# A change to a kernel

A Trainium2 kernel in raw Bass. Each change is traced through the code before it is run; then its result is given, and at the end why.

## The inputs

The reference program's inputs, by name, type and shape:

~~~text
L0_attn_x: float32 [16, 256, 128]
L0_attn_W: float32 [128, 384]
L0_attn_b: float32 [384]
L0_ffn_gamma_light: float32 [128]
L0_ffn_wq_light: float32 [128, 512]
L0_ffn_wkv_light: float32 [128, 1024]
L0_ffn_wo_light: float32 [512, 128]
L0_ffn_q_routing_token: float32 [128]
L0_ffn_kv_routing_token: float32 [128]
L0_ffn_gamma_heavy: float32 [128]
L0_ffn_wq_heavy: float32 [128, 512]
L0_ffn_wkv_heavy: float32 [1024, 128]
L0_ffn_wo_heavy: float32 [512, 128]
L0_c: float32 [16, 128]
L0_wmod: float32 [128, 768]
~~~

## The kernel

This version passes the check below. Parts that the changes do not touch are left out, as marked.

~~~python
from contextlib import ExitStack
import numpy as np
import concourse.bass as bass
from concourse import mybir
from concourse.alu_op_type import AluOpType as ALU
ACT = mybir.ActivationFunctionType
AX = mybir.AxisListType
F32 = mybir.dt.float32
F32R = mybir.dt.float32r
P = 128
B, N, D = 16, 256, 128
C = N // P
HEADS, DH = 8, 64
HID = HEADS * DH
NQ = 128
K_Q, K_KV = NQ * 9 / 8, float(N)
CD_ITERS = 50
LN_EPS = 1e-5
MASKED = -9.0e15
ATTN_SCALE = float(D) ** -0.5
HEAD_SCALE = float(DH) ** -0.5
PAIRS = B // 2
def at_least(eng, sem, value):
    if isinstance(value, int) and value <= 0:
# ... lines 25 to 35 stand in the diff
    stages, extra = phase
    for t in range(first, end):
        for lag, f in stages:
            if 0 <= t - lag < units * PAIRS:
                f(*divmod(t - lag, units))
        if extra is not None:
            extra(*divmod(t, units))
def loop(eng, phase, units, pairs):
    stages, extra = phase
    with eng.Fori(*pairs) as p:
        for k in range(units):
            for lag, f in stages:
# ... lines 48 to 59 stand in the diff
    for t in range(H_AT, H_AT_END):
        steps(phase_h, UNITS_LH, t - H_AT, t - H_AT + 1)
        steps(phase_l, UNITS_LH, t, t + 1)
    steps(phase_h, UNITS_LH, H_AT_END - H_AT, UNITS_LH * LOOP_H[0])
    loop(eng, phase_h, UNITS_LH, LOOP_H)
    steps(phase_h, UNITS_LH, UNITS_LH * LOOP_H[1], H_END)
def is_unit(g, *units):
    return isinstance(g, int) and g in units
def adaln_routed_attention(nc, x, w_attn, b_attn, gamma_l, wq_l, wkv_l, wo_l, q_tok, kv_tok,
                           gamma_h, wq_h, wkv_h, wo_h, c, wmod, out):
    with ExitStack() as ctx:
        def sb(name, shape, dt=F32):
            return ctx.enter_context(nc.sbuf_tensor(name, shape, dt))
        def sem(name):
            return ctx.enter_context(nc.semaphore(name))
        ps = [ctx.enter_context(nc.psum_tensor(f"bank{i}", [P, 512], F32)) for i in range(8)]
        xh_dram = nc.dram_tensor("xh_scratch", [B, P, C * D], F32).ap()
        mod_rows_dram = nc.dram_tensor("mod_rows_scratch", [B, 4, D], F32).ap()
# ... lines 78 to 86 left out
        mod_bc = sb("mod_bc", [P, B, 4, D])
# ... lines 88 to 90 left out
        gam_col = sb("gam_col", [P, 2])
        gam_sc = sb("gam_sc", [P, 2])
        b_col = sb("b_col", [P, 2])
        bq_sc = sb("bq_sc", [P, 1])
        modT = sb("modT", [P, 2, B])
        w_at = sb("w_at", [P, 3 * D])
        wmod_sb = sb("wmod_sb", [P, 6 * D])
        wo_l_sb = sb("wo_l_sb", [P, 4, D])
        wo_h_sb = sb("wo_h_sb", [P, 4, D])
        U_w = [sb(f"U_w_{s}", [P, HEADS, D], F32R) for s in ("hi", "lo")]
        V_w = [sb(f"V_w_{s}", [P, HID], F32R) for s in ("hi", "lo")]
        T_w = sb("T_w", [P, HEADS, D])
        VH_w = [sb(f"VH_w_{s}", [P, HID], F32R) for s in ("hi", "lo")]
# ... lines 104 to 106 left out
        R = 2 * B
# ... lines 108 to 117 left out
        score = sb("score", [R, N])
        left = [sb(f"left{i}", [R, N]) for i in two]
        top8 = [sb(f"top8{i}", [R, 8]) for i in two]
        w1m = sb("w1m", [R, N])
        wsel = sb("wsel", [R, 2, N])
# ... lines 123 to 132 left out
        late = sb
        sb = lambda name, shape, dt=F32: early.enter_context(nc.sbuf_tensor(name, shape, dt))
        wq_raw = sb("wq_raw", [P, 2, HID])
        wkv_raw = sb("wkv_raw", [P, 2 * HID])
        wk_hT = sb("wk_hT", [P, 4, D])
        wv_hT = sb("wv_hT", [P, 4, D])
# ... lines 139 to 182 left out
        xt = [[sb(f"xt{i}{s}", [P, N], F32R) for s in ("hi", "lo")] for i in two]
        U = [[sb(f"U{i}{s}", [P, HEADS, N], F32R) for s in ("hi", "lo")] for i in two]
# ... lines 185 to 193 left out
        G = [sb(f"G{i}", [P, C, NQ]) for i in two]
        GT = [sb(f"GT{i}", [P, C, P]) for i in two]
        xq = [sb(f"xq{i}", [P, NQ]) for i in two]
        rt = [sb(f"rt{i}", [P, D]) for i in two]
        ob = [sb(f"ob{i}", [P, C, D]) for i in two]
# ... lines 199 to 205 stand in the diff
        c_exp, c_den, c_act, cT_ps, cT_sb = sem("c_exp"), sem("c_den"), sem("c_act"), sem("cT_ps"), sem("cT_sb")
        col_ps, row_ps, col_sb, row_sb, gate_done, fix_done = (
            sem("col_ps"), sem("row_ps"), sem("col_sb"), sem("row_sb"), sem("gate_done"), sem("fix_done"))
        w_small, w_ps, w_tr, w_prod, v_scaled, w_hi, w_split = (
            sem("w_small"), sem("w_ps"), sem("w_tr"), sem("w_prod"), sem("v_scaled"), sem("w_hi"), sem("w_split"))
        a = {n: sem("a_" + n) for n in (
# ... lines 212 to 214 left out
        r = {n: sem("r_" + n) for n in (
            "Sd", "Sp", "rows", "smax", "m", "t", "e", "ln", "na", "tf", "sc", "top", "left", "w1", "w", "selp",
            "selT", "cum", "pp", "pos")}
        lt = {n: sem("l_" + n) for n in (
            "xt0", "xt1", "up", "vp", "hi", "lo", "v", "Sp", "mx", "p", "ri", "pn", "PTp", "PT", "Op", "oT", "outp", "fin", "x")}
        hv = {n: sem("h_" + n) for n in (
            "xt0", "xt1", "G", "xqp", "xq", "gtp", "gt", "tp", "thi", "tlo", "vp", "v", "Sp", "mx", "p", "ri", "pn",
# ... lines 222 to 228 stand in the diff
            return k // 4
        W_PIECES = ("wq light", "wk light", "even light", "odd light", "wq heavy", "even heavy", "odd heavy", "wv heavy")
        TRANSPOSED = (0, 1, 4)
        def evacuated(n):
            if n in TRANSPOSED:
                return w_tr, TRANSPOSED.index(n) + 1
# ... lines 235 to 254 stand in the diff
            def load_light(p, k):
                b = 2 * p + k
                at_least(sp, lt["Sp"], 4 * (b - 1))
                sp.dma_start(xt[k][0][:, :].bitcast(F32), XT_hi[:, b, :].bitcast(F32)).then_inc(lt[f"xt{k}"], 16)
                sp.dma_start(xt[k][1][:, :].bitcast(F32), XT_lo[:, b, :].bitcast(F32)).then_inc(lt[f"xt{k}"], 16)
            with sp.Fori(0, PAIRS - 2) as p:
                for k in range(2):
                    keep_rows(p, k)
            sp.wait_ge(w_split, 3)
            sp.wait_ge(a["xlo"], 2)
            for k in range(2):
                load_light(0, k)
            for p in range(PAIRS - 2, PAIRS):
                for k in range(2):
                    keep_rows(p, k)
            sp.wait_ge(a["xlo"], B)
# ... lines 271 to 273 left out
            for k in range(2):
                sp.wait_ge(a[f"xhd{k}"], 16 * PAIRS)
            def load_heavy(p, k):
# ... lines 277 to 279 left out
                if is_unit(b, 0, 1):
                    sp.wait_ge(lt["Sp"], 4 * (B - 1 + b))
                sp.dma_start(xt[k][0][:, :].bitcast(F32), XT_hi[:, b, :].bitcast(F32)).then_inc(hv[f"xt{k}"], 16)
                sp.dma_start(xt[k][1][:, :].bitcast(F32), XT_lo[:, b, :].bitcast(F32)).then_inc(hv[f"xt{k}"], 16)
                sp.dma_start(xh[k][:, :, :].rearrange("p c d -> p (c d)"), xh_dram[b]).then_inc(hv[f"xt{k}"], 16)
            def store(p, k):
                b = 2 * p + k
                sp.wait_ge(hv["ob"], b + 1)
                sp.dma_start(out[b].rearrange("(c p) d -> p c d", p=P), ob[k][:, :, :]).then_inc(hv[f"out{k}"], 16)
# ... lines 289 to 298 left out
            for k in range(2):
                sp.wait_ge(hv[f"out{k}"], 16 * PAIRS)
        @block.gpsimd
        def _(pool):
# ... lines 303 to 316 left out
                               base=0, channel_multiplier=1).then_inc(g_tab, 1)
# ... lines 318 to 326 stand in the diff
                pool.tensor_tensor(X[:, b], X[:, b], ao[k][:, :, :], ALU.add).then_inc(a["x1"], 1)
# ... lines 328 to 330 left out
                pool.tensor_tensor(rs2[k][:, :], ve2[k][:, :], neg_half[:, 0:C], ALU.pow).then_inc(a["rs"], 1)
# ... lines 332 to 339 stand in the diff
                at_least(pool, a["ss"], 2 * (b - 1))
                at_least(pool, a["xh"], 2 * (b - 1))
                pool.tensor_tensor(h2[k][:, :, :], hm[k][:, :, :],
                                   mod_bc[:, b, 2:3, :].broadcast_to([P, C, D]), ALU.add).then_inc(a["h2"], 1)
# ... lines 344 to 353 left out
            def add_light(p, k):
# ... lines 355 to 358 left out
                pool.tensor_tensor(X[:, b, w, :], X[:, b, w, :], tmp[w][:, 0, :], ALU.add).then_inc(lt["x"], 1)
# ... lines 360 to 365 left out
            def add_heavy(p, k):
# ... lines 367 to 371 left out
                pool.tensor_tensor(ob[b_par(k)][:, :, :], X[:, b], tmp[b_par(k)][:, :, :], ALU.add)\
                    .then_inc(hv["ob"], 1)
            run_phases(pool, ([(4, residual), (5, modulate), (4, ln2_rstd), (6, rms)], None),
# ... lines 375 to 377 left out
        def _(act):
# ... lines 379 to 399 stand in the diff
            def ln1(p, k):
                b = 2 * p + k
                if isinstance(b, int):
# ... lines 403 to 420 left out
            def w_evac(p, k):
                n = 2 * p + k - 1
                if isinstance(n, int) and n in TRANSPOSED:
                    act.wait_ge(w_ps, n + 1)
                    dst = (wqT[:, 0], wkT[:, :, :], wqT[:, 1])[TRANSPOSED.index(n)]
                    act.activation(dst, ps[7][:, :].rearrange("p (q d) -> p q d", q=4), ACT.Copy).then_inc(w_tr, 1)
# ... lines 427 to 432 stand in the diff
                act.activation(kT[k][:, :], ps[2][:, N:2 * N], ACT.Identity, bias=b_col[:, 1:2]).then_inc(a["qkT"], 1)
# ... lines 434 to 465 left out
            def u_hi(p, k):
                b, j = 2 * p + k // 4, k % 4
                act.wait_ge(lt["up"], 4 * b + j + 1)
                act.activation(U[b_par(k)][0][:, 2 * j:2 * j + 2, :], ps[7 * (j == 1)][:, :].rearrange("p (h t) -> p h t", h=2),
                               ACT.Copy).then_inc(lt["hi"], 1)
# ... lines 471 to 492 left out
            def cd_act(p, k):
                u = 8 * p + k
                if not isinstance(p, int) or CD_FIRST <= u < CD_FIRST + CD_ITERS:
                    cd_sums(u - CD_FIRST)
                elif u == CD_FIRST + CD_ITERS + 1:
# ... lines 498 to 506 stand in the diff
                act.activation(pt[k % 2][:, :], ps[4 + k % 2][:, :], ACT.Copy).then_inc(lt["PT"], 1)
            def xq_evac(p, k):
# ... lines 509 to 512 left out
                act.activation(xq[b_par(k)][:, :], ps[1][:, 0:NQ], ACT.Copy).then_inc(hv["xq"], 1)
# ... lines 514 to 520 left out
            def t_hi(p, k):
                g, j = 8 * p + k, k % 4
                act.wait_ge(hv["tp"], g + 1)
                act.activation(U[b_par(k)][0][:, 2 * j:2 * j + 2, 0:NQ],
                               ps[0][:, 0:2 * NQ].rearrange("p (h t) -> p h t", h=2), ACT.Copy).then_inc(hv["thi"], 1)
            def exps_h(p, k):
                g = 8 * p + k
                act.wait_ge(hv["mx"], g + 1)
                if is_unit(g, 0, 1, 2, 3):
                    act.wait_ge(lt["PTp"], 8 * PAIRS - 3 + g)
# ... lines 531 to 541 left out
            def pt_evac_h(p, k):
                g = 8 * p + k
                act.wait_ge(hv["PTp"], g + 1)
                if is_unit(g, 0):
                    act.wait_ge(lt["Op"], 8 * PAIRS)
# ... lines 547 to 553 left out
        def _(pe):
# ... lines 555 to 568 left out
            pe.wait_ge(w_at_in, 16)
            def w_piece(p, k):
# ... lines 571 to 573 left out
                if n == 0:
                    pe.wait_ge(col_sb, 2)
                    pe.wait_ge(wl_in, 32)
                else:
                    pe.wait_ge(*evacuated(n - 1))
                if n == 4:
                    pe.wait_ge(wh_in, 80)
# ... lines 581 to 602 left out
            def query_key(p, k):
# ... lines 604 to 607 left out
                pe.matmul(ps[2][:, N:2 * N], w_at[:, D:2 * D], hT[k][:, :], start=True, stop=True).then_inc(a["qkp"], 1)
# ... lines 609 to 669 left out
            def project_v(p, k):
# ... lines 671 to 673 left out
                if w == 0:
                    pe.wait_ge(lt["lo"], 4 * b + 2)
# ... lines 676 to 680 left out
            def scores(p, k):
                g, b, j, par = 8 * p + k, 2 * p + k // 4, k % 4, b_par(k)
                w, half = j // 2, j % 2
                pe.wait_ge(lt["lo"], 4 * b + (2 if j == 0 else 4))
# ... lines 685 to 718 left out
            def out_light(p, k):
# ... lines 720 to 723 left out
                if is_unit(g, 1):
                    pe.wait_ge(a["xlo"], B)
                    pe.wait_ge(wo_in, 32)
                at_least(pe, lt["fin"], 2 * b + w)
                if isinstance(g, int) and g + OUT_LAG >= H_AT:
                    pe.wait_ge(hv["xq"], (g + OUT_LAG - H_AT) // 4 + 1)
                for q in range(4):
                    mm = pe.matmul(ps[1][:, 0:D], oT[w][:, q, :], wo_l_sb[:, q, :], start=(q == 0), stop=(q == 3))
# ... lines 732 to 738 stand in the diff
                        for i in range(C):
# ... lines 740 to 746 stand in the diff
                    pe.matmul(ps[0][:, B:2 * B], ones[:, :], selT[:, 1, 0, 0:B], start=False, stop=True).then_inc(r["cum"], 1)
            def gather(p, k):
# ... lines 749 to 753 left out
                if is_unit(b, 0, 1, 2):
                    pe.wait_ge(lt["fin"], min(2 * B, (H_AT + 4 * b - OUT_LAG) // 2))
                at_least(pe, hv["gt"], b - 1)
                for i in range(C):
                    mm = pe.matmul(ps[1][:, 0:NQ], xh[par][:, i, :], G[par][:, i, :], start=(i == 0), stop=(i == C - 1))
# ... lines 759 to 769 left out
            def project_h(p, k):
# ... lines 771 to 788 left out
            def scores_h(p, k):
                g, b, j, par = 8 * p + k, 2 * p + k // 4, k % 4, b_par(k)
                pe.wait_ge(hv["tlo"], g + 1)
                if is_unit(g, 0):
                    pe.wait_ge(lt["p"], 32 * PAIRS)
# ... lines 794 to 798 left out
            def p_transpose_h(p, k):
                g = 8 * p + k
                pe.wait_ge(hv["pn"], g + 1)
                if is_unit(g, 0):
                    pe.wait_ge(lt["PT"], 8 * PAIRS)
# ... lines 804 to 807 left out
            def values_h(p, k):
# ... lines 809 to 811 left out
                if is_unit(g, 0):
                    pe.wait_ge(lt["oT"], 8 * PAIRS)
# ... lines 814 to 821 left out
            def out_heavy(p, k):
# ... lines 823 to 826 left out
                pe.wait_ge(hv["xq"], min(b + 4, B) if isinstance(b, int) else b + 4)
# ... lines 828 to 833 left out
            def scatter(p, k):
# ... lines 835 to 842 left out
            run_phases(pe, ([(0, h_transpose), (2, value_a), (3, values_a), (1, scores_a), (0, query_key), (6, x_transpose),
                             (2, p_transpose_a)], extra_a),
                       ([(3, scores), (0, project), (OUT_LAG, out_light), (5, p_transpose), (6, values), (0, project_v)],
                        selection),
                       ([(6, values_h), (0, gather), (0, project_vh), (7, g_transpose), (4, p_transpose_h),
                         (0, project_h), (9, out_heavy), (10, scatter), (1, scores_h)], None))
        @block.vector
        def _(dve):
            def mean_var(st, t, mean, ve, three, six, seven, base=0):
                (me, ce), (mo, co) = (st[..., 1], st[..., 2]), (st[..., 4], st[..., 5])
                dve.tensor_tensor(t[0], me, mo, ALU.add).then_inc(three, 1)
                dve.tensor_tensor(t[1], me, mo, ALU.subtract).then_inc(three, 1)
                dve.tensor_tensor(t[2], ce, co, ALU.add).then_inc(three, 1)
                dve.wait_ge(three, 3 * base + 3)
                dve.tensor_scalar(mean, t[0], 0.5, None, ALU.mult).then_inc(six, 1)
                dve.scalar_tensor_tensor(t[3], t[1], 0.25, t[1], ALU.mult, ALU.mult).then_inc(six, 1)
                dve.tensor_scalar(t[4], t[2], 1.0 / D, LN_EPS, ALU.mult, ALU.add).then_inc(six, 1)
                dve.wait_ge(six, 3 * base + 3)
                dve.tensor_tensor(ve, t[3], t[4], ALU.add).then_inc(seven, 1)
            def stats1(i):
                dve.wait_ge(x_in[i], 16)
                for b in range(4 * i, 4 * i + 4):
                    for q in range(C):
                        dve.bn_stats(st1[:, b, q, :], X[:, b, q, :]).then_inc(st1_done, 1)
            def mean_var1(n, lo, hi):
                dve.wait_ge(st1_done, C * hi)
                mean_var(st1[:, lo:hi, :, :].rearrange("p b c s -> p (b c) s"), [t1[:, i, C * lo:C * hi] for i in range(5)],
                         mean1[:, C * lo:C * hi], ve1[:, C * lo:C * hi], mv1_sums, mv1_parts, ve1_done, n)
            def neg_mean_rstd(n, lo, hi):
                dve.wait_ge(rs1_done, n + 1)
                dve.scalar_tensor_tensor(nm1[:, C * lo:C * hi], mean1[:, C * lo:C * hi], -1.0, rs1[:, C * lo:C * hi],
                                         ALU.mult, ALU.mult).then_inc(nm1_done, 1)
            dve.wait_ge(c_exp, 1)
            dve.tensor_scalar(c_d[:, :], c_e[:, :], 1.0, None, ALU.add).then_inc(c_den, 1)
            dve.wait_ge(c_den, 1)
            dve.reciprocal(c_r[:, :], c_d[:, :]).then_inc(c_den, 1)
            dve.wait_ge(c_den, 2)
# ... lines 880 to 891 stand in the diff
            dve.tensor_copy(modT[:, 0, :], ps[7][:, 0:B]).then_inc(col_sb, 1)
# ... lines 893 to 899 stand in the diff
            dve.scalar_tensor_tensor(gate_a[:, :, :], gates, -1.0, gates, ALU.mult, ALU.max).then_inc(gate_done, 1)
            dve.tensor_copy(mod_fix[:, 2, :], mod_raw[:, 1, :]).then_inc(fix_done, 1)
            dve.tensor_scalar(mod_fix[:, 1, :], mod_raw[:, 2, :], 1.0, None, ALU.add).then_inc(fix_done, 1)
            dve.wait_ge(gate_done, 2)
            dve.tensor_scalar(gate_m[:, :, :], gate_a[:, :, :], 0.25, None, ALU.max).then_inc(gate_done, 1)
# ... lines 905 to 919 stand in the diff
            dve.wait_ge(g_tab, 5)
            def w_prods(p, k):
                n = 2 * p + k - 1
                if not isinstance(n, int) or not 0 <= n <= len(W_PIECES):
# ... lines 924 to 930 left out
                elif n == 8:
# ... lines 932 to 936 left out
                elif n not in TRANSPOSED:
                    dve.wait_ge(w_ps, n + 1)
                    if n == 7:
                        dve.tensor_scalar(v_big[:, 1, :], ps[7][:, :], gam_col[:, 1:2], None, ALU.mult).then_inc(w_prod, 1)
                    else:
                        dst, j = (big, 0) if n < 4 else (T_w, 1)
                        i = int("odd" in W_PIECES[n])
                        dve.scalar_tensor_tensor(dst[:, i:HEADS:2, :], ps[7][:, :].rearrange("p (h d) -> p h d", h=4),
                                                 gam_sc[:, j:j + 1], gam_bc[:, j:j + 1, :].broadcast_to([P, 4, D]),
                                                 ALU.mult, ALU.mult).then_inc(w_prod, 1)
            def v_evac(p, k):
# ... lines 948 to 950 left out
                dve.tensor_tensor(va[k][:, :, :], ps[3][:, 0:N].rearrange("p (c d) -> p c d", c=C),
                                  bv_bc[:, None, :].broadcast_to([P, C, D]), ALU.add).then_inc(a["v"], 1)
# ... lines 953 to 960 left out
            def mask_max(p, k):
                for i, (s, e) in enumerate(((0, P), (P, 3 * P))):
                    dve.tensor_tensor_reduce(sm[k][:, s:e], ps[4][:, s:e], mask[:, s:e], 1.0, -3.0e38, ALU.add, ALU.max,
                                             mxa[k][:, i:i + 1]).then_inc(a["sm"], 1)
            def neg_max_a(p, k):
# ... lines 966 to 968 left out
                dve.tensor_scalar(nmxa[k][:, :], mxa[k][:, :], -1.0, None, ALU.mult).then_inc(a["nmx"], 1)
            def attn_out(p, k):
# ... lines 971 to 978 stand in the diff
                                             mod_bc[:, b, 0, :], ALU.mult, ALU.mult).then_inc(a["ao"], 1)
# ... lines 980 to 987 left out
            def var_eps(p, k):
# ... lines 989 to 991 left out
                dve.tensor_scalar(ve2[k][:, :], mv2[k][:, :, 1], LN_EPS, None, ALU.add).then_inc(a["ve"], 1)
# ... lines 993 to 1013 left out
            def xhat(p, k):
# ... lines 1015 to 1018 left out
                for i in range(C):
                    dve.tensor_scalar(xhs[k][:, i, :], h2[k][:, i, :], rn[k][:, i:i + 1], float(D) ** 0.5,
                                      ALU.mult, ALU.mult).then_inc(a["xh"], 1)
# ... lines 1022 to 1026 left out
            def score_rows(n):
# ... lines 1028 to 1032 left out
                else:
                    dve.wait_ge(r["Sp"], 1)
                    dve.tensor_copy(s_rows[:, :], ps[6][0:R, 0:N]).then_inc(r["rows"], 1)
# ... lines 1036 to 1041 stand in the diff
            def cd_next(n):
                if is_unit(n, 1):
                    dve.wait_ge(r["smax"], 1)
                dve.wait_ge(r["ln"], n)
                dve.tensor_scalar(cd_na[:, :], cd_ln[:, :], cd_m[:, :], log_k[:, :], ALU.add, ALU.subtract)\
# ... lines 1047 to 1052 left out
            def u_lo(p, k):
                b, j, par = 2 * p + k // 4, k % 4, b_par(k)
                dve.wait_ge(lt["hi"], 4 * b + j + 1)
                dve.tensor_tensor(U[par][1][:, 2 * j:2 * j + 2, :], ps[7 * (j == 1)][:, :].rearrange("p (h t) -> p h t", h=2),
                                  U[par][0][:, 2 * j:2 * j + 2, :].bitcast(F32), ALU.subtract).then_inc(lt["lo"], 1)
# ... lines 1058 to 1062 left out
            def recip(p, k):
                g = 8 * p + k
# ... lines 1065 to 1071 stand in the diff
                at_least(dve, lt["Op"], g - 1)
                dve.tensor_copy(pt[k % 2][:, :], ps[4 + k % 2][:, :]).then_inc(lt["PT"], 1)
            def finish_light(p, k):
# ... lines 1075 to 1079 left out
                dve.tensor_tensor(tmp[w][:, 0, :], ps[1][:, 0:D], mod_bc[:, b, 3, :], ALU.mult).then_inc(lt["fin"], 1)
            def top_round(n):
                src = score if n == 0 else left[(n + 1) % 2]
                if n:
                    dve.wait_ge(r["left"], n)
                dve.max(top8[n % 2][:, :], src[:, :]).then_inc(r["top"], 1)
                dve.wait_ge(r["top"], n + 1)
                dve.match_replace(left[n % 2][:, :], top8[n % 2][:, :], src[:, :], -1.0).then_inc(r["left"], 1)
            def cd_dve(p, k):
                u = 8 * p + k
                if not isinstance(p, int) or CD_FIRST < u < CD_FIRST + CD_ITERS:
                    cd_next(u - CD_FIRST)
                elif u == CD_FIRST + CD_ITERS:
                    dve.wait_ge(r["ln"], CD_ITERS)
                    dve.tensor_scalar(cd_na[:, :], cd_ln[:, :], cd_m[:, :], log_k[:, :], ALU.add, ALU.subtract)\
                        .then_inc(r["na"], 1)
                    dve.wait_ge(r["na"], CD_ITERS)
                    dve.tensor_scalar(cd_t[:, :], s_rows[:, :], cd_na[:, :], 0.0, ALU.subtract, ALU.min).then_inc(r["tf"], 1)
# ... lines 1098 to 1117 stand in the diff
                                      selT[:, 1, :, 0:B], ALU.mult).then_inc(r["pp"], 1)
                    dve.wait_ge(r["pp"], 1)
                    dve.tensor_scalar(pos[:, :, :], pos_p[:, :, :], -1.0, None, ALU.add).then_inc(r["pos"], 1)
            def one_hot(p, k):
# ... lines 1122 to 1124 left out
                if is_unit(b, 0):
                    dve.wait_ge(r["pos"], 1)
                at_least(dve, hv["gtp"], b - 1)
                for i in range(C):
                    dve.tensor_scalar(G[par][:, i, :], iota[:, :], pos[:, i, bass.ds(b, 1)], None, ALU.is_equal)\
                        .then_inc(hv["G"], 1)
            def t_lo(p, k):
                g, b, j, par = 8 * p + k, 2 * p + k // 4, k % 4, b_par(k)
                dve.wait_ge(hv["thi"], g + 1)
                dve.tensor_tensor(U[par][1][:, 2 * j:2 * j + 2, 0:NQ],
                                  ps[0][:, 0:2 * NQ].rearrange("p (h t) -> p h t", h=2),
                                  U[par][0][:, 2 * j:2 * j + 2, 0:NQ].bitcast(F32), ALU.subtract).then_inc(hv["tlo"], 1)
# ... lines 1137 to 1155 left out
            def o_evac_h(p, k):
# ... lines 1157 to 1161 left out
                dve.tensor_copy(oT[par][:, j, :], ps[6][:, 0:NQ]).then_inc(hv["oT"], 1)
# ... lines 1163 to 1198 left out
~~~

## The check

Each version is built for the chip and then run in the instruction-level simulator with its race detector on. The run must end, and the outputs must be finite and agree with the reference within bounds. A version can fail by a data race, a semaphore race, a deadlock, NaN or inf, wrong values, a read of memory that it has not written, or a refusal by the build. The simulator fills memory that was never written with NaN and refuses most reads of bytes that still belong to an earlier tile.

## Change 1, to the kernel above

~~~diff
--- before.py
+++ after.py
@@ -25,11 +25,11 @@
         return
     eng.wait_ge(sem, value)
 UNITS_A, UNITS_LH = 2, 8
-LOOP_A, LOOP_L, LOOP_H = (5, PAIRS), (3, PAIRS - 1), (3, PAIRS)
+LOOP_A, LOOP_L, LOOP_H = (5, PAIRS), (3, PAIRS - 2), (3, PAIRS)
 L_AT = UNITS_A * PAIRS
 L_AT_END = L_AT + 7
 SELECTION = UNITS_LH * PAIRS
-H_AT = SELECTION + 3
+H_AT = SELECTION + 2
 H_AT_END = SELECTION + 10
 H_END = UNITS_LH * PAIRS + 13
 def steps(phase, units, first, end):
@@ -48,12 +48,15 @@
                 f(p + (k - lag) // units, (k - lag) % units)
             if extra is not None:
                 extra(p, k)
-def run_phases(eng, phase_a, phase_l, phase_h, late=0):
+def run_phases(eng, phase_a, phase_l, phase_h, late=0, l_before=L_AT_END):
     steps(phase_a, UNITS_A, 0, UNITS_A * LOOP_A[0])
     loop(eng, phase_a, UNITS_A, LOOP_A)
     for t in range(L_AT, L_AT_END):
-        steps(phase_a, UNITS_A, t, t + 1)
+        if t < l_before:
+            steps(phase_a, UNITS_A, t, t + 1)
         steps(phase_l, UNITS_LH, max(0, t - L_AT - late), t - L_AT - late + 1)
+        if t >= l_before:
+            steps(phase_a, UNITS_A, t, t + 1)
     steps(phase_l, UNITS_LH, L_AT_END - L_AT - late, UNITS_LH * LOOP_L[0])
     loop(eng, phase_l, UNITS_LH, LOOP_L)
     steps(phase_l, UNITS_LH, UNITS_LH * LOOP_L[1], H_AT)
@@ -199,7 +202,8 @@
         x_in = [sem(f"x_in{i}") for i in range(4)]
         c_in, wmod_in, w_at_in, wl_in, wh_in, wo_in = (sem("c_in"), sem("wmod_in"), sem("w_at_in"), sem("wl_in"),
                                                        sem("wh_in"), sem("wo_in"))
-        col_in, bc_in, mod_out, mod_in = sem("col_in"), sem("bc_in"), sem("mod_out"), sem("mod_in")
+        col_in, bc_in, gam_in, mod_out = sem("col_in"), sem("bc_in"), sem("gam_in"), sem("mod_out")
+        mod_in = [sem(f"mod_in{i}") for i in range(2)]
         g_const, g_tab = sem("g_const"), sem("g_tab")
         st1_done, mv1_sums, mv1_parts, ve1_done, rs1_done, nm1_done = (
             sem("st1_done"), sem("mv1_sums"), sem("mv1_parts"), sem("ve1_done"), sem("rs1_done"), sem("nm1_done"))
@@ -222,7 +226,10 @@
             "PTp", "PT", "Op", "oT", "outp", "rt", "scp", "fin", "ob", "out0", "out1")}
         block = ctx.enter_context(nc.Block())
         CD_FIRST = 8 * (PAIRS - 1) - CD_ITERS
-        TOP_FIRST = CD_FIRST + CD_ITERS + 2
+        TOP_FIRST = CD_FIRST + CD_ITERS + 1
+        ACT_PT = CD_FIRST + CD_ITERS - 6
+        MOD_FIRST = 4
+        ROUNDS = NQ // 8
         ROWS_AT = B + 4
         OUT_LAG = 8
         def b_par(k):
@@ -235,20 +242,23 @@
             return w_prod, sum(i not in TRANSPOSED for i in range(n + 1))
         @block.sync
         def _(sp):
-            for j in range(2):
-                sp.dma_start(b_col[:, j:j + 1], b_attn[j * D:(j + 1) * D].rearrange("(p a) -> p a", a=1)).then_inc(col_in, 16)
             for i in range(4):
                 sp.dma_start(X[:, 4 * i:4 * i + 4, :, :],
                              x[4 * i:4 * i + 4].rearrange("b (c p) d -> p b c d", p=P)).then_inc(x_in[i], 16)
+                if i == 0:
+                    sp.dma_start(w_at[:, :], w_attn).then_inc(w_at_in, 16)
+            sp.dma_start(wq_raw[:, 0, :], wq_l).then_inc(wl_in, 16)
+            sp.dma_start(wkv_raw[:, :], wkv_l).then_inc(wl_in, 16)
             for dst, src in ((bv_bc[:, :], b_attn[2 * D:3 * D]), (gam_bc[:, 0, :], gamma_l), (gam_bc[:, 1, :], gamma_h),
                              (tok_bc[:, 0, :], q_tok), (tok_bc[:, 1, :], kv_tok)):
                 sp.dma_start(dst, src.rearrange("(a d) -> a d", a=1).broadcast_to([P, D])).then_inc(bc_in, 16)
             sp.wait_ge(fix_done, 3)
             sp.dma_start(mod_rows_dram, mod_fix[:, :, :]).then_inc(mod_out, 16)
             sp.wait_ge(mod_out, 16)
-            sp.dma_start(mod_bc[:, :, :, :].rearrange("p b j d -> p (b j d)"),
-                         mod_rows_dram.rearrange("b j d -> (b j d)").rearrange("(a n) -> a n", a=1)
-                         .broadcast_to([P, B * 4 * D])).then_inc(mod_in, 16)
+            for i, (lo, hi) in enumerate(((0, MOD_FIRST), (MOD_FIRST, B))):
+                sp.dma_start(mod_bc[:, lo:hi].rearrange("p b j d -> p (b j d)"),
+                             mod_rows_dram[lo:hi].rearrange("b j d -> (b j d)").rearrange("(a n) -> a n", a=1)
+                             .broadcast_to([P, (hi - lo) * 4 * D])).then_inc(mod_in[i], 16)
             def keep_rows(p, k):
                 sp.wait_ge(a["xh"], 4 * p + 2 * k + 2)
                 sp.dma_start(xh_dram[2 * p + k], xhs[k][:, :, :].rearrange("p c d -> p (c d)")).then_inc(a[f"xhd{k}"], 16)
@@ -318,9 +328,19 @@
             pool.affine_select(mask[:, 2 * P:3 * P], mask[:, 2 * P:3 * P], pattern=[[-1, P]], compare_op=ALU.is_ge,
                                fill=MASKED, base=0, channel_multiplier=1).then_inc(g_tab, 1)
             pool.memset(log_k[0:B, :], float(np.log(np.float32(K_Q)))).then_inc(g_tab, 1)
-            for n, (lo, hi) in enumerate(((0, 4 * C), (4 * C, B * C))):
+            def rstd1(n, lo, hi):
                 pool.wait_ge(ve1_done, n + 1)
                 pool.tensor_tensor(rs1[:, lo:hi], ve1[:, lo:hi], neg_half[:, lo:hi], ALU.pow).then_inc(rs1_done, 1)
+            pool.dma_start(wq_raw[:, 1, :], wq_h).then_inc(wh_in, 16)
+            kv_rows = wkv_h.rearrange("(q i t m) d -> i t m q d", i=2, t=2, m=DH)
+            for i in range(2):
+                pool.dma_start(wk_hT[i * DH:(i + 1) * DH, :, :], kv_rows[i, 0]).then_inc(wh_in, 16)
+                if i == 1:
+                    rstd1(0, 0, 4 * C)
+                pool.dma_start(wv_hT[i * DH:(i + 1) * DH, :, :], kv_rows[i, 1]).then_inc(wh_in, 16)
+            pool.dma_start(wo_l_sb[:, :, :], wo_l.rearrange("(q p) d -> p q d", p=P)).then_inc(wo_in, 16)
+            pool.dma_start(wo_h_sb[:, :, :], wo_h.rearrange("(q p) d -> p q d", p=P)).then_inc(wo_in, 16)
+            rstd1(1, 4 * C, B * C)
             def residual(p, k):
                 b = 2 * p + k
                 pool.wait_ge(a["ao"], 2 * b + 2)
@@ -332,8 +352,8 @@
             def modulate(p, k):
                 b = 2 * p + k
                 pool.wait_ge(a["hn"], 2 * b + 2)
-                if isinstance(b, int) and b == 0:
-                    pool.wait_ge(mod_in, 16)
+                if is_unit(b, 0, MOD_FIRST):
+                    pool.wait_ge(mod_in[b // MOD_FIRST], 16)
                 pool.tensor_tensor(hm[k][:, :, :], hn[k][:, :, :],
                                    mod_bc[:, b, 1:2, :].broadcast_to([P, C, D]), ALU.mult).then_inc(a["hm"], 1)
                 pool.wait_ge(a["hm"], b + 1)
@@ -379,21 +399,12 @@
             act.preload_act_table_set("natural_log_exp_and_others")
             act.dma_start(c_sb[:, :], c).then_inc(c_in, 16)
             act.dma_start(wmod_sb[:, :], wmod).then_inc(wmod_in, 16)
-            act.dma_start(w_at[:, :], w_attn).then_inc(w_at_in, 16)
-            act.dma_start(gam_col[:, 0:1], gamma_l.rearrange("(p a) -> p a", a=1)).then_inc(col_in, 16)
-            act.dma_start(gam_col[:, 1:2], gamma_h.rearrange("(p a) -> p a", a=1)).then_inc(col_in, 16)
-            act.dma_start(wq_raw[:, 0, :], wq_l).then_inc(wl_in, 16)
-            act.dma_start(wkv_raw[:, :], wkv_l).then_inc(wl_in, 16)
-            act.dma_start(wq_raw[:, 1, :], wq_h).then_inc(wh_in, 16)
-            kv_rows = wkv_h.rearrange("(q i t m) d -> i t m q d", i=2, t=2, m=DH)
-            for i in range(2):
-                act.dma_start(wk_hT[i * DH:(i + 1) * DH, :, :], kv_rows[i, 0]).then_inc(wh_in, 16)
-                act.dma_start(wv_hT[i * DH:(i + 1) * DH, :, :], kv_rows[i, 1]).then_inc(wh_in, 16)
-            act.dma_start(wo_l_sb[:, :, :], wo_l.rearrange("(q p) d -> p q d", p=P)).then_inc(wo_in, 16)
-            act.dma_start(wo_h_sb[:, :, :], wo_h.rearrange("(q p) d -> p q d", p=P)).then_inc(wo_in, 16)
+            for j in range(2):
+                act.dma_start(b_col[:, j:j + 1], b_attn[j * D:(j + 1) * D].rearrange("(p a) -> p a", a=1)).then_inc(col_in, 16)
             act.wait_ge(c_in, 16)
             act.activation(c_e[:, :], c_sb[:, :], ACT.Exp, scale=-1.0).then_inc(c_exp, 1)
-            act.wait_ge(w_small, 2)
+            act.dma_start(gam_col[:, 0:1], gamma_l.rearrange("(p a) -> p a", a=1)).then_inc(gam_in, 16)
+            act.dma_start(gam_col[:, 1:2], gamma_h.rearrange("(p a) -> p a", a=1)).then_inc(gam_in, 16)
             act.wait_ge(col_sb, 2)
             rs1_bc = rs1[:, :].rearrange("p (b c) -> p b c", c=C)
             nm1_bc = nm1[:, :].rearrange("p (b c) -> p b c", c=C)
@@ -427,6 +438,9 @@
             def qk_evac(p, k):
                 b = 2 * p + k
                 act.wait_ge(a["qkp"], b + 1)
+                if is_unit(b, 0):
+                    act.wait_ge(w_small, 1)
+                    act.wait_ge(col_in, 32)
                 at_least(act, a["Sp"], b - 1)
                 act.activation(qT[k][:, :], ps[2][:, 0:N], ACT.Identity, bias=bq_sc[:, :], scale=ATTN_SCALE)\
                     .then_inc(a["qkT"], 1)
@@ -498,9 +512,9 @@
                     act.wait_ge(r["tf"], 1)
                     act.activation(score[:, :], cd_t[:, :], ACT.Exp).then_inc(r["sc"], 1)
             def pt_evac_act(p, k):
-                if not is_unit(p, PAIRS - 1):
-                    return
                 g = 8 * p + k
+                if not (isinstance(g, int) and g >= ACT_PT):
+                    return
                 act.wait_ge(lt["PTp"], g + 1)
                 act.wait_ge(lt["Op"], g - 1)
                 act.wait_ge(lt["PT"], g)
@@ -732,7 +746,7 @@
                 mm.then_inc(lt["outp"], 1)
             def selection(p, k):
                 u = 8 * p + k
-                if is_unit(u, SELECTION + 1):
+                if is_unit(u, SELECTION):
                     pe.wait_ge(r["w"], 2)
                     pe.wait_ge(lt["lo"], 4 * B)
                     for n in range(2):
@@ -740,7 +754,7 @@
                             mm = pe.transpose(ps[0][:, (n * C + i) * R:(n * C + i + 1) * R],
                                               wsel[:, n, i * P:(i + 1) * P], ident[0:R, 0:R])
                     mm.then_inc(r["selp"], 1)
-                if is_unit(u, SELECTION + 2):
+                if is_unit(u, SELECTION + 1):
                     pe.wait_ge(r["selT"], 1)
                     pe.matmul(ps[0][:, 0:B], tri[:, :], selT[:, 1, 0, 0:B], start=True, stop=True)
                     pe.matmul(ps[0][:, B:2 * B], tri[:, :], selT[:, 1, 1, 0:B], start=True, stop=False)
@@ -880,12 +894,9 @@
             dve.wait_ge(c_in, 16)
             dve.tensor_tensor(c_s[:, :], c_sb[:, :], c_r[:, :], ALU.mult).then_inc(c_act, 1)
             stats1(0)
-            mean_var1(0, 0, 4)
             dve.wait_ge(cT_ps, 1)
             dve.tensor_copy(cT[:, :], ps[4][:, 0:B]).then_inc(cT_sb, 1)
-            dve.wait_ge(col_in, 64)
-            dve.tensor_scalar(gam_sc[:, :], gam_col[:, :], HEAD_SCALE, None, ALU.mult).then_inc(w_small, 1)
-            dve.tensor_scalar(bq_sc[:, :], b_col[:, 0:1], ATTN_SCALE, None, ALU.mult).then_inc(w_small, 1)
+            mean_var1(0, 0, 4)
             stats1(1)
             neg_mean_rstd(0, 0, 4)
             dve.wait_ge(col_ps, 1)
@@ -893,7 +904,6 @@
             dve.tensor_scalar(modT[:, 1, :], ps[7][:, B:2 * B], 1.0, None, ALU.add).then_inc(col_sb, 1)
             dve.wait_ge(row_ps, 1)
             dve.tensor_copy(mod_raw[:, :, :], ps[5][0:B, :].rearrange("b (j d) -> b j d", j=4)).then_inc(row_sb, 1)
-            stats1(2)
             dve.wait_ge(row_sb, 1)
             gates = mod_raw[:, 0:4:3, :]
             dve.tensor_scalar(gate_s[:, :, :], gates, 0.0, 2.0, ALU.is_ge, ALU.mult).then_inc(gate_done, 1)
@@ -905,15 +915,19 @@
             dve.wait_ge(gate_done, 3)
             dve.scalar_tensor_tensor(mod_fix[:, 0:4:3, :], gate_s[:, :, :], -1.0, gate_m[:, :, :], ALU.add, ALU.mult)\
                 .then_inc(fix_done, 1)
+            stats1(2)
+            dve.wait_ge(col_in, 32)
+            dve.tensor_scalar(bq_sc[:, :], b_col[:, 0:1], ATTN_SCALE, None, ALU.mult).then_inc(w_small, 1)
             stats1(3)
             mean_var1(1, 4, B)
+            dve.wait_ge(gam_in, 32)
+            dve.tensor_scalar(gam_sc[:, :], gam_col[:, :], HEAD_SCALE, None, ALU.mult).then_inc(w_small, 1)
             dve.wait_ge(wl_in, 32)
             dve.tensor_scalar(v_big[:, 0, :], wkv_raw[:, HID:2 * HID], gam_col[:, 0:1], None, ALU.mult).then_inc(v_scaled, 1)
             dve.wait_ge(v_scaled, 1)
             dve.tensor_copy(V_w[0][:, :], v_big[:, 0, :]).then_inc(w_hi, 1)
             dve.wait_ge(w_hi, 1)
             dve.tensor_tensor(V_w[1][:, :], v_big[:, 0, :], V_w[0][:, :].bitcast(F32), ALU.subtract).then_inc(w_split, 1)
-            neg_mean_rstd(1, 4, B)
             dve.memset(cd_t[:, :], 0.0).then_inc(r["t"], 1)
             dve.memset(cd_m[:, :], 0.0).then_inc(r["m"], 1)
             dve.wait_ge(bc_in, 16 * 5)
@@ -971,8 +985,8 @@
                 b = 2 * p + k
                 dve.wait_ge(a["ri"], b + 1)
                 dve.wait_ge(a["Op"], b + 1)
-                if isinstance(b, int) and b == 0:
-                    dve.wait_ge(mod_in, 16)
+                if is_unit(b, 0, MOD_FIRST):
+                    dve.wait_ge(mod_in[b // MOD_FIRST], 16)
                 at_least(dve, a["x1"], b - 1)
                 for i in range(C):
                     dve.scalar_tensor_tensor(ao[k][:, i, :], ps[6][:, i * P:(i + 1) * P], rinva[k][:, i:i + 1],
@@ -1036,6 +1050,8 @@
                     dve.wait_ge(r["rows"], 1)
                     dve.tensor_reduce(smax[:, :], s_rows[:, :], AX.X, ALU.max).then_inc(r["smax"], 1)
             def extra_a(p, k):
+                if is_unit(2 * p + k, 2):
+                    neg_mean_rstd(1, 4, B)
                 w_prods(p, k)
                 if is_unit(2 * p + k, ROWS_AT, ROWS_AT + 1):
                     score_rows(2 * p + k - ROWS_AT)
@@ -1065,7 +1081,7 @@
                 dve.wait_ge(lt["p"], 4 * g + 4)
                 dve.reciprocal(rinv[k % 4][:, :], sums[k % 4][:, :]).then_inc(lt["ri"], 1)
             def pt_evac(p, k):
-                if is_unit(p, PAIRS - 1):
+                if isinstance(p, int) and 8 * p + k >= ACT_PT:
                     return
                 g = 8 * p + k
                 dve.wait_ge(lt["PTp"], g + 1)
@@ -1098,20 +1114,23 @@
                 elif TOP_FIRST <= u < SELECTION:
                     if u == TOP_FIRST:
                         dve.wait_ge(r["sc"], 1)
-                    for n in range(3 * (u - TOP_FIRST), min(3 * (u - TOP_FIRST + 1), NQ // 8)):
+                    if u == TOP_FIRST + 1:
+                        dve.tensor_scalar(w1m[:, :], score[:, :], -1.0, 1.0, ALU.mult, ALU.add).then_inc(r["w1"], 1)
+                    share = SELECTION - TOP_FIRST
+                    for n in range(-(-(u - TOP_FIRST) * ROUNDS // share), -(-(u - TOP_FIRST + 1) * ROUNDS // share)):
                         top_round(n)
+                    if u == TOP_FIRST + 1:
+                        dve.wait_ge(r["w1"], 1)
+                        dve.tensor_tensor(wsel[:, 0, :], score[:, :], w1m[:, :], ALU.add).then_inc(r["w"], 1)
+                    if u == SELECTION - 1:
+                        dve.wait_ge(r["left"], ROUNDS)
+                        dve.tensor_scalar(wsel[:, 1, :], left[(ROUNDS - 1) % 2][:, :], -1.0, None, ALU.is_equal)\
+                            .then_inc(r["w"], 1)
                 elif u == SELECTION:
-                    dve.tensor_scalar(w1m[:, :], score[:, :], -1.0, 1.0, ALU.mult, ALU.add).then_inc(r["w1"], 1)
-                    dve.wait_ge(r["w1"], 1)
-                    dve.tensor_tensor(wsel[:, 0, :], score[:, :], w1m[:, :], ALU.add).then_inc(r["w"], 1)
-                    dve.wait_ge(r["left"], NQ // 8)
-                    dve.tensor_scalar(wsel[:, 1, :], left[(NQ // 8 - 1) % 2][:, :], -1.0, None, ALU.is_equal)\
-                        .then_inc(r["w"], 1)
-                elif u == SELECTION + 1:
                     dve.wait_ge(r["selp"], 1)
                     dve.tensor_copy(selT[:, :, :, :].rearrange("p n c r -> p (n c r)"), ps[0][:, 0:2 * C * R])\
                         .then_inc(r["selT"], 1)
-                elif u == SELECTION + 2:
+                elif u == SELECTION + 1:
                     dve.wait_ge(r["cum"], 1)
                     dve.wait_ge(r["selT"], 1)
                     dve.tensor_tensor(pos_p[:, :, :], ps[0][:, 0:C * B].rearrange("p (c b) -> p c b", c=C),
~~~

### Trace

1. Hunks in order.
- Constants: LOOP_L ends at 6, H_AT is 66; `run_phases` gains `l_before`.
- Semaphores: `gam_in` added, `mod_in` becomes a pair. TOP_FIRST is 57, ACT_PT 50, MOD_FIRST 4, ROUNDS 16.
- Sync queue: takes `w_at`, `wq_raw[:,0]`, `wkv_raw`; `mod_bc` loads in two pieces.
- Pool: takes the heavy weight and wo DMAs; `rstd1` is interleaved.
- Scalar: loads `b_col` and `gam_col`; the `w_small` wait moves to `qk_evac`. `pt_evac_act` starts at g=50.
- PE: selection moves to units 64 and 65.
- Vector: prologue reordered, `neg_mean_rstd(1)` moved to unit 2, `pt_evac` limit, top-8 rounds over 7 units, `w1m` and `wsel` earlier.

2. DMA counts. `wl_in`: two DMAs, 32; waits are 32. `wh_in`: one plus four, 80; PE waits 80. `wo_in`: 32, `out_light` waits 32. `w_at_in` 16. `col_in`: now only the two b_col loads, 32; both printed waits say 32. `gam_in` 32, waited before `gam_sc` and before `v_big` reads `gam_col`. Every wait is for the full total, so none can be met by a partial mix. The moved DMAs are plain copies with no cast, legal from each new queue.

3. Does `mod_bc` get read before its second piece? Piece 0 covers b 0..3, piece 1 b 4..15. `modulate` has lag 5, so b=4 runs at t=9, inside the static t<10; `is_unit(4,0,4)` gives index 1. The loop starts with b=5. `attn_out` sits between values_a (lag 3) and residual (lag 4), so b=4 is static too. `finish_light` follows both waits on Vector. No read gets ahead.

4. `w_small`: `bq_sc` increments first, `gam_sc` second. `qk_evac(0)` waits 1, hence `bq_sc`; it also waits `col_in` 32 for `b_col`. Nobody waits for 2 any longer, so is `gam_sc` ordered before `w_prods` reads it on Vector? After `gam_sc`, Vector issues `v_big` with `v_scaled` and waits `dve.wait_ge(v_scaled, 1)`. The Trainium skill's PSUM page calls the Vector queue strict FIFO, and its VectorE page finds that one intervening op removes the stale read. The wait on `v_scaled`, which `v_big` increments after `gam_sc` on the same queue, closes it.

5. Prologue deadlock? Pool's `rstd1(0)` needs `ve1_done` 1: Vector needs c, x_in[0], cT_ps, none from Pool's later lines. `neg_mean_rstd(0)` needs rs1_done 1. `rstd1(1)` needs ve1_done 2 after `stats1(3)`, before any phase. `neg_mean_rstd(1)` at unit 2 serves b≥4; Vector's work up to t=2 needs only b≤2. Sync waits `fix_done`, which needs PE's rows and Vector. No cycle.

6. `l_before`: no caller shown in a hunk passes it, so `t < l_before` holds for all t in 16..22 and the order is the old one.

7. Loop split. Light: static 0..23, loop 24..47, static 48..65, then 66..73 beside heavy 0..7; heavy continues at 8. Contiguous. `cd_dve` in the loop covers u 24..47, all within 7..55.

8. `pt_evac` switch. At t≥48 p is an int; g=50 occurs past t=50, static on both engines, and the loop's g is below 48. g≤49 goes to Vector, g≥50 to Scalar. Scalar waits `lt["PT"]` ≥ g, so g=50 waits for all fifty Vector increments. The two incrementers are ordered; `lt["Op"]` ≥ g-1 frees `pt[k % 2]`.

9. Rounds: share=7. The bounds are ceil(16i/7): 0,3,5,7,10,12,14,16, each of 16 rounds once. `w1m` at u=58 reads `score` after the `sc` wait at 57; `wsel[:,0]` waits `w1`. At u=63 `left` ≥16 is waited and `left[1]` read, the buffer of round 15. `r["w"]` reaches 2 only then. PE at 64 waits 2 and `lt["lo"]` 64, so bank 0 is free. Vector at 64 waits `selp`, PE at 65 waits `selT`, Vector at 65 waits `cum`: all moved by one together.

10. Does Vector at u=57 hang on `sc`? Scalar makes `score` at u=57 after `tf`, made by Vector at u=56. Earlier there was a tick of slack. A cycle needs a Scalar stage ahead of `cd_act` waiting, directly or through another engine, on Vector work behind `cd_dve`. The Scalar and Vector stage lists are left out, so this stays open as a risk. Likewise `u_lo` must not follow the selp wait at tick 64.

11. Heavy start at 66. `gather(0)` waits fin min(32,(66-8)//2)=29; light outs fall on odd g, and by tick 65 PE has issued g=57, number 28, so 29 exist. `gather(1)` at 70 waits 31: g=61 at tick 69 is the 31st. `gather(2)` waits 32: g=63 at tick 71. In reverse, `out_light(59)` at 67 waits xq 1, g=61 at 69 waits 1, g=63 at 71 waits 2, after gathers at 66 and 70. Bank 1 alternates correctly. If `finish_light` lagged 9 instead of 8, Vector's heavy stage might block it; that list is left out.

12. Other heavy first waits. `scores_h(0)` at 67 wants lt p 256: light scores of g=63 run at 66, and exps must finish before p_transpose's lag 5, so by Scalar tick 67; `project_h(1)` precedes `scores_h(0)` on PE, so Scalar is not held by it. `p_transpose_h(0)` at 70 wants PT 64, with light p_transpose of g=63 at 68. `values_h(0)` at 72 wants oT 64, with light values at 69. `U[1]`: light scores of g=63 at 66, heavy b=1 at 70. `v[0]`: light values of g=59 at 65, heavy from 66, in PE order. Bank 0: `project_h` depends on xq, thus on `G`, which follows `pos`, after `pos_p` read the bank.

13. Forecast. Counts, buffers and banks agree under the new constants. The riskiest new accesses are `gather`'s writes of bank 1 at tick 66, closed by the fin wait of 29, and the tighter same-tick wait on `sc`, whose stage order is unseen. A deadlock there is the main alternative; nothing printed shows one, so a pass is expected.

Verdict before the run: it passes the check (chance of passing: 75 in 100).

### Result

The version passed the check.

## Why change 1 passed

A near version deadlocked:

~~~text
DeadlockException: Deadlock detected!
simulate(): machine quiescent with 7 timeline(s) still parked — deadlock:
  Core 0: DVE waits for PE, PE waits for DVE.
  The program has branches, so an instruction said to be still to come may never run.
  Core 0: DVE is stuck at I-6681 (EventSemaphore, just before kernel.py:983): a_Op (Sem153) is 15 and must be >= 16. PE I-3237 (Matmult, kernel.py:641) would add 1, but comes 7 instructions after I-3228, where PE is stuck.
[cut]
~~~

From that version to this one (the hunks that bear on the fault; 14 others are left out):

~~~diff
--- before.py
+++ after.py
@@ -851,5 +860,5 @@
                         selection),
                        ([(6, values_h), (0, gather), (0, project_vh), (7, g_transpose), (4, p_transpose_h),
-                         (0, project_h), (9, out_heavy), (10, scatter), (1, scores_h)], None), l_before=L_AT + 2)
+                         (0, project_h), (9, out_heavy), (10, scatter), (1, scores_h)], None))
         @block.vector
         def _(dve):
~~~

The place most easily broken is the hand-over from phase A to the light phase, t = 16..22. The code's rule is that each engine runs its instructions in order, so engines that share a tick must take the two phases in an order that cannot close a cycle of waits.

This change gives `run_phases` the choice: `if t < l_before:` runs phase A first, `if t >= l_before:` runs it after the light steps. The default `l_before=L_AT_END` is 23, so with the default the first branch always holds. The PE call ends `(1, scores_h)], None))` with no fifth argument, so PE keeps phase A first.

The near version's PE call ended `l_before=L_AT + 2`, that is 18. `(3, values_a)` handles unit 15 at t = 18, so its matmuls then stood behind PE's light steps of that tick. The message shows DVE needing `a_Op` at 16 with 15 reached, and the PE matmul that would supply it 7 instructions after I-3228, where PE is stuck. `attn_out` holds that wait, `dve.wait_ge(a["Op"], b + 1)`. PE waits for DVE in turn, likely for a light-phase evacuation that DVE issues after `attn_out`; the message as printed does not name PE's semaphore.

The 14 other differing hunks are left out, so what they change cannot be read here; the wait and the matmul that the message names fit the printed one.

On a chip. No chip run of this version is shown, and a pass in the simulator leaves that open.

The trace in hindsight. Step 6 decided it: the default 23 exceeds every t in 16..22, so the old order stays. It closed this without asking what the other order would do, and named the wait on `sc` as the main danger instead. Step 11 is false at "g=57, number 28": outputs fall on g = 1, 3, ..., 57, so g = 57 is number 29, which is what the wait of 29 needs. Its other counts recompute. Step 10 rested on left-out stage lists; the run settles in the simulator that neither the same-tick wait on `sc` nor the tick-64 order deadlocks. Step 11's doubt about the lag of `finish_light` is settled likewise. Step 3's place for `attn_out` and step 12's Scalar tick for the exps also rested on left-out lists.

To carry over. When a change lets one engine reorder two phases within a shared tick, take the last unit of the earlier phase and check that its producer does not stand behind a wait on an engine that itself waits for that unit.
